# A change to a kernel

A Trainium2 kernel in Tile for eight cores. Each change is traced through the code before it is run; then its result is given, and at the end why.

## The reference

~~~python
import numpy as np
import jax
import jax.numpy as jnp
def _softmax(x, axis=-1):
    return jax.nn.softmax(x, axis=axis)
def _gelu(x):
    return jax.nn.gelu(x, approximate=True)
def _silu(x):
    return jax.nn.silu(x)
def _sigmoid(x):
    return jax.nn.sigmoid(x)
def _layernorm(x, axis=-1, eps=1e-05):
    m = jnp.mean(x, axis=axis, keepdims=True)
    v = jnp.var(x, axis=axis, keepdims=True)
    return (x - m) / jnp.sqrt(v + eps)
def _scatter_add(tgt, idx, src, axis=0):
    return tgt.at[idx].add(src)
def _segment_sum(src, seg, n):
    return jax.ops.segment_sum(src, seg, n)
kernel_name = 'mk_seq_postln_d1_jaxref_r8_ef3ef9'
def setup_float32(seed: int=0):
    np.random.seed(seed)
    _w = jnp.asarray
    def _L0_attn_setup():
        import jax, jax.numpy as jnp
        import numpy as np
        HIDDEN = 512
        NHQ = 32
        NHKV = 8
        HEAD_DIM = HIDDEN // NHQ
        THETA = 10000.0
        def _rope(x, theta_base):
            b, h, s, d = x.shape
            inv_freq = 1.0 / theta_base ** (jnp.arange(0, d, 2, dtype=jnp.float32)[:d // 2] / d)
            freqs = jnp.arange(s, dtype=jnp.float32)[:, None] * inv_freq[None, :]
            cos = jnp.cos(freqs).astype(x.dtype)
            sin = jnp.sin(freqs).astype(x.dtype)
            x1, x2 = (x[..., :d // 2], x[..., d // 2:])
            return jnp.concatenate([x1 * cos - x2 * sin, x2 * cos + x1 * sin], axis=-1)
        key = jax.random.key(0)
        ks = jax.random.split(key, 5)
        std = 1.0 / np.sqrt(HIDDEN)
        x = jax.random.normal(ks[0], (2, 256, HIDDEN), dtype=jnp.float32)
        Wq = jax.random.normal(ks[1], (HIDDEN, HIDDEN), dtype=jnp.float32) * std
        Wk = jax.random.normal(ks[2], (HIDDEN, NHKV * HEAD_DIM), dtype=jnp.float32) * std
        Wv = jax.random.normal(ks[3], (HIDDEN, NHKV * HEAD_DIM), dtype=jnp.float32) * std
        Wo = jax.random.normal(ks[4], (HIDDEN, HIDDEN), dtype=jnp.float32) * std
        return {'x': x, 'Wq': Wq, 'Wk': Wk, 'Wv': Wv, 'Wo': Wo}
    _L0_attn_in = _L0_attn_setup()
    def _L0_ffn_setup():
        import jax, jax.numpy as jnp
        import numpy as np
        TOP_K = 2
        key = jax.random.key(0)
        k0, k1, k2 = jax.random.split(key, 3)
        B, S, D, H, E = (4, 256, 512, 512, 8)
        sc = 1.0 / np.sqrt(D).astype(np.float32)
        x = jax.random.normal(k0, (B, S, D), dtype=jnp.float32)
        W_gate = jax.random.normal(k1, (D, E), dtype=jnp.float32) * sc
        b_gate = jnp.zeros((E,), dtype=jnp.float32)
        W_e = jax.random.normal(k2, (E, D, H), dtype=jnp.float32) * sc
        b_e = jnp.zeros((E, H), dtype=jnp.float32)
        return {'x': x, 'W_gate': W_gate, 'b_gate': b_gate, 'W_e': W_e, 'b_e': b_e}
    _L0_ffn_in = _L0_ffn_setup()
    _d = {'L0_attn_x': _L0_attn_in['x'], 'L0_attn_Wq': _L0_attn_in['Wq'], 'L0_attn_Wk': _L0_attn_in['Wk'], 'L0_attn_Wv': _L0_attn_in['Wv'], 'L0_attn_Wo': _L0_attn_in['Wo'], 'L0_ffn_W_gate': _L0_ffn_in['W_gate'], 'L0_ffn_b_gate': _L0_ffn_in['b_gate'], 'L0_ffn_W_e': _L0_ffn_in['W_e'], 'L0_ffn_b_e': _L0_ffn_in['b_e']}
    _x0 = _d['L0_attn_x']
    _d['L0_attn_x'] = jax.random.normal(jax.random.fold_in(jax.random.key(0), 1), (2, 1024, 512), dtype=_x0.dtype)
    del _x0
    return _d
def reference_float32(L0_attn_x, L0_attn_Wq, L0_attn_Wk, L0_attn_Wv, L0_attn_Wo, L0_ffn_W_gate, L0_ffn_b_gate, L0_ffn_W_e, L0_ffn_b_e):
    def _L0_attn_ref(x, Wq, Wk, Wv, Wo):
        import jax, jax.numpy as jnp
        import numpy as np
        HIDDEN = 512
        NHQ = 32
        NHKV = 8
        HEAD_DIM = HIDDEN // NHQ
        THETA = 10000.0
        def _rope(x, theta_base):
            b, h, s, d = x.shape
            inv_freq = 1.0 / theta_base ** (jnp.arange(0, d, 2, dtype=jnp.float32)[:d // 2] / d)
            freqs = jnp.arange(s, dtype=jnp.float32)[:, None] * inv_freq[None, :]
            cos = jnp.cos(freqs).astype(x.dtype)
            sin = jnp.sin(freqs).astype(x.dtype)
            x1, x2 = (x[..., :d // 2], x[..., d // 2:])
            return jnp.concatenate([x1 * cos - x2 * sin, x2 * cos + x1 * sin], axis=-1)
        b, s, _ = x.shape
        q_per_kv = NHQ // NHKV
        q = (x @ Wq).reshape(b, s, NHQ, HEAD_DIM).transpose(0, 2, 1, 3)
        k = (x @ Wk).reshape(b, s, NHKV, HEAD_DIM).transpose(0, 2, 1, 3)
        v = (x @ Wv).reshape(b, s, NHKV, HEAD_DIM).transpose(0, 2, 1, 3)
        q = _rope(q, THETA)
        k = _rope(k, THETA)
        qg = q.reshape(b, NHKV, q_per_kv, s, HEAD_DIM)
        scores = jnp.einsum('bkgqd,bkmd->bkgqm', qg, k) / np.sqrt(HEAD_DIM)
        causal = jnp.tril(jnp.ones((s, s), dtype=bool))
        scores = jnp.where(causal, scores, -jnp.inf)
        attn = jax.nn.softmax(scores, axis=-1)
        out = jnp.einsum('bkgqm,bkmd->bkgqd', attn, v)
        out = out.reshape(b, NHQ, s, HEAD_DIM).transpose(0, 2, 1, 3).reshape(b, s, HIDDEN)
        return out @ Wo
    def _L0_ffn_ref(x, W_gate, b_gate, W_e, b_e):
        import jax, jax.numpy as jnp
        import numpy as np
        TOP_K = 2
        logits = x @ W_gate + b_gate
        _, top_idx = jax.lax.top_k(logits, TOP_K)
        y_all = jax.nn.relu(jnp.einsum('bsd,edh->bseh', x, W_e) + b_e)
        y = jnp.take_along_axis(y_all, top_idx[..., None], axis=2)
        return y.mean(axis=2)
    x = L0_attn_x
    x = _layernorm(x + _L0_attn_ref(x, L0_attn_Wq, L0_attn_Wk, L0_attn_Wv, L0_attn_Wo), axis=-1)
    x = _layernorm(x + _L0_ffn_ref(x, L0_ffn_W_gate, L0_ffn_b_gate, L0_ffn_W_e, L0_ffn_b_e), axis=-1)
    return x
_drawn_inputs = setup_float32
def setup_float32(seed=0):
    import zlib
    import numpy as np
    out = dict(_drawn_inputs(seed))
    spreads = {'L0_ffn_b_gate': (0.0, 0.1), 'L0_ffn_b_e': (0.0, 0.1)}
    factors = {}
    for name, (base, spread) in spreads.items():
        noise = np.random.default_rng([zlib.crc32(name.encode()), seed]).standard_normal(out[name].shape)
        drawn = base * np.exp(spread * noise) if base else spread * noise
        out[name] = jnp.asarray(drawn.astype(out[name].dtype))
    for name, factor in factors.items():
        out[name] = (out[name] * factor).astype(out[name].dtype)
    return out
def setup_inputs():
    return {k: jnp.asarray(v).astype(jnp.bfloat16) for k, v in setup_float32(0).items()}
def reference(**inputs):
    out = reference_float32(**{k: v.astype(jnp.float32) for k, v in inputs.items()})
    return jax.tree.map(lambda v: v.astype(jnp.bfloat16), out)
~~~

## The kernel

This version passes the check below.

~~~python
from contextlib import ExitStack
import ml_dtypes
import numpy as np
import concourse.bass as bass
from concourse import mybir
from concourse.libnrt import PhysicalAddress, get_dma_mask_from_physical, logical_to_physical_core_id
BF = mybir.dt.bfloat16
F32 = mybir.dt.float32
F16 = mybir.dt.float16
ALU = mybir.AluOpType
ACTF = mybir.ActivationFunctionType
ENG = mybir.EngineType
AX = mybir.AxisListType
S, D, NH, NKV, HD, E = 1024, 512, 32, 8, 16, 8
P = 128
def input_shard_spec():
    return {"L0_attn_x": ("core_a", None, None)}
def _tables():
    inv = 1.0 / 10000.0 ** (np.arange(0, HD, 2, dtype=np.float32) / HD)
    fr = np.arange(S, dtype=np.float32)[:, None] * inv[None, :]
    cos, sin = np.cos(fr), np.sin(fr)
    cosf = np.concatenate([cos, cos], 1)
    sinf = np.concatenate([-sin, sin], 1)
    c = np.arange(256)
    kt = np.zeros((5, P, 256), np.float32)
    for i in range(5):
        tok = 4 * c + i if i < 4 else 4 * (32 * (c // 128) + c % 32) + c % 128 // 32
        for j in range(4):
            kt[i, 32 * j:32 * j + 16] = cosf[tok].T
            kt[i, 32 * j + 16:32 * j + 32] = sinf[tok].T
    qt = np.zeros((4, P, 2, 32), np.float32)
    for i in range(4):
        t = 4 * (128 * np.arange(2)[None, :] + np.arange(128)[:, None]) + i
        qt[i, :, :, :16] = cosf[t]
        qt[i, :, :, 16:] = sinf[t]
    m, j, r, g = np.ogrid[:64, :2, :4, :32]
    tm = np.stack([np.where(4 * (32 * j + g) + r <= 4 * m + i, 0.0, -1e30).reshape(64, 256) for i in range(4)])
    mk = np.zeros((4, P, 32), np.float32)
    for i in range(4):
        for r in range(4):
            for g in range(32):
                mk[i, 32 * r + g] = (4 * g + r <= 4 * np.arange(32) + i)
    return kt, qt.reshape(4, P, 64), mk, tm
def kernel(tc, ins, outs):
    nc = tc.nc
    x, out = ins["L0_attn_x"], outs[0]
    Wq, Wk, Wv, Wo = (ins["L0_attn_" + n] for n in ("Wq", "Wk", "Wv", "Wo"))
    Wg, bg, We, be = (ins["L0_ffn_" + n] for n in ("W_gate", "b_gate", "W_e", "b_e"))
    kt_np, qt_np, mk_np, tm_np = _tables()
    bfnp = ml_dtypes.bfloat16
    ktab_d = nc.inline_tensor(kt_np.astype(np.float16), name="ktab")
    qtab_d = nc.inline_tensor(qt_np.astype(np.float32), name="qtab")
    mask_d = nc.inline_tensor(mk_np.astype(bfnp), name="cmask")
    tmask_d = nc.inline_tensor(tm_np.astype(bfnp), name="tmaskd")
    nbe_d = nc.dram_tensor("nbe_dram", [E, D], BF)
    pid = nc.partition_id()
    ii = pid & 3
    b4 = pid & 4
    with ExitStack() as st:
        cst = st.enter_context(tc.sbuf_pool(name="cst", bufs=1))
        wk2 = st.enter_context(tc.sbuf_pool(name="wk2", bufs=2))
        ppool = st.enter_context(tc.sbuf_pool(name="pp", bufs=6))
        rpool = st.enter_context(tc.sbuf_pool(name="rp", bufs=6))
        psO = st.enter_context(tc.psum_pool(name="psO", bufs=1))
        psM = st.enter_context(tc.psum_pool(name="psM", bufs=3))
        st_ps = st.enter_context(ExitStack())
        pz = {"s": st_ps.enter_context(tc.psum_pool(name="psS", bufs=2))}
        idf = cst.tile([P, P + 64], BF, name="ident_sb")
        ident = idf[:, 0:P]
        fold = idf[:, P:P + 64]
        x_sb = cst.tile([64, 4, D], BF, name="x_sb")
        Wk_sb = cst.tile([P, 4, 128], BF, name="Wk_sb")
        Wv_sb = cst.tile([P, 4, 128], BF, name="Wv_sb")
        Wq_sb = cst.tile([P, 4, D], BF, name="Wq_sb")
        ktab = cst.tile([P, 2, 256], F16, name="ktab_sb")
        qtab = cst.tile([P, 2, 32], F32, name="qtab_sb")
        mask = cst.tile([P, 32], BF, name="mask_sb")
        xo = cst.tile([P, 2, D], BF, name="xo")
        ones = cst.tile([P, P], BF, name="ones")
        Wo_sb = cst.tile([P, 4, D], BF, name="Wo_sb")
        Wg_sb = cst.tile([P, 4, E], BF, name="Wg_sb")
        We_sb = cst.tile([P, E, 4, D], BF, name="We_sb")
        bgb = cst.tile([P, E], BF, name="bgb")
        bE = cst.tile([E, D], BF, name="bE")
        nbE = cst.tile([E, D], BF, name="nbE")
        nb2 = cst.tile([P, 4, D], BF, name="nb2")
        warm = cst.tile([P, 512], BF, name="warm")
        scr = cst.tile([P, 1], F32, name="scr")
        mhalf = cst.tile([P, 1], F32, name="mhalf")
        half = cst.tile([P, 1], F32, name="half")
        epsc = cst.tile([P, 1], F32, name="epsc")
        nc.vector.memset(warm[:], 0.0)
        nc.vector.memset(mhalf[:], -0.5)
        xon = x.rearrange("o (t p r) d -> t p (o r) d", t=2, p=P, r=4)
        Wqv = Wq.rearrange("(p k) n -> p k n", p=P)
        def load(eng, *which):
            for w in which:
                eng.dma_start(out=dmas[w][0], in_=dmas[w][1])
        dmas = dict(
            x=(x_sb[:].rearrange("p r d -> p (r d)"), x.rearrange("o (p r) d -> p (o r) d", r=4)[0:64]),
            Wk=(Wk_sb[:], Wk.rearrange("(p k) n -> p k n", p=P)),
            xo0=(xo[:, 0:1], xon[0][:, bass.ds(ii, 1), :]), xo1=(xo[:, 1:2], xon[1][:, bass.ds(ii, 1), :]),
            Wq0=(Wq_sb[:, :, 0:256], Wqv[:, :, 0:256]), Wq1=(Wq_sb[:, :, 256:512], Wqv[:, :, 256:512]),
            qtab=(qtab[:].rearrange("p t n -> p (t n)"), qtab_d[bass.ds(ii, 1), :, :].rearrange("o p n -> (o p) n")),
            kt0=(ktab[:, 1], ktab_d[4]), kto=(ktab[:, 0:1], ktab_d[bass.ds(ii, 1), :, :].rearrange("o p n -> p o n")),
            Wv=(Wv_sb[:], Wv.rearrange("(p k) n -> p k n", p=P)), Wo=(Wo_sb[:], Wo.rearrange("(p k) n -> p k n", p=P)),
            mask=(mask[:], mask_d[bass.ds(ii, 1), :, :].rearrange("o p n -> (o p) n")),
            Wg=(Wg_sb[:], Wg.rearrange("(p k) n -> p k n", p=P)), be=(bE[:], be[:, :]),
            bg=(bgb[:], bg.rearrange("(o e) -> o e", o=1).to_broadcast([P, E])))
        for e in range(E):
            dmas[f"We{e}"] = (We_sb[:, e], We[e].rearrange("(p k) n -> p k n", p=P))
        def warmup(n, wps=None):
            if wps is None:
                wps = psM.tile([P, 512], F32, name="wps", tag="m")[:]
            for i in range(n):
                nc.tensor.matmul(wps, lhsT=warm[:, 0:P], rhs=warm[:, 0:wps.free_size()], start=True, stop=True)
        Vaug = cst.tile([P, 8, 8, 32], BF, name="Vaug")
        WkE = cst.tile([P, 4, 8, 2, HD], BF, name="WkE")
        xT = cst.tile([P, 4, 2, P], BF, name="xT")
        xq = [cst.tile([P, 4, P], BF, name=f"xq{t}") for t in range(2)]
        KT0 = cst.tile([P, 2, 2, P], BF, name="KT0")
        kvm = [cst.tile([P, 3, 64 + 64 * i], BF, name=f"kvm{i}") for i in range(2)]
        kve = [cst.tile([P, 8, 3, 64 + 64 * i], BF, name=f"kve{i}") for i in range(2)]
        sel = [cst.tile([P, 3, 2 + 2 * i, P], BF, name=f"sel{i}") for i in range(2)]
        QT = [cst.tile([P, 2, 4, P], BF, name=f"QT{t}") for t in range(2)]
        WoC = cst.tile([P, 4, D], BF, name="WoC")
        mxd = cst.tile([P, 4, 64], BF, name="mxd")
        O_tok = [cst.tile([64, D], BF, name=f"O_tok{s}") for s in range(4)]
        wmean = cst.tile([P, 4], F32, name="wmean")
        pinv = cst.tile([P, 1], BF, name="pinv")
        ninv = cst.tile([P, 1], BF, name="ninv")
        xhl = cst.tile([P, 4], F32, name="xhl")
        wtree = cst.tile([P, 4, 512], F32, name="wtree")
        land = [cst.tile([64, 8, 2 if i == 0 else 1, D], BF, name=f"land{i}") for i in range(3)]
        groups = [list(range(8))]
        mine = cst.tile([1, 1], F32, name="mine")
        every = cst.tile([1, 8, 1], F32, name="every")
        good = cst.tile([1, 1], mybir.dt.int32, name="good")
        rcpA = cst.tile([64, 8, 16], F32, name="rcpA")
        nmask = cst.tile([P, 32], F32, name="nmask")
        tmask = cst.tile([64, 256], BF, name="tmask")
        shared = [l[:] for l in land]
        st_cc = st.enter_context(ExitStack())
        cc = st_cc.enter_context(tc.collective(replica_groups=groups, shared_outs=shared + [every[:]] + [k[:] for k in kve], sems=6))
        def key_rows(j, hf, hs):
            if j < 2:
                return KT0[hs, hf, j]
            return sel[0][hs, hf, j - 2] if j < 4 else sel[1][hs, hf, j - 4]
        def x_tr(r, act):
            ps = psM.tile([P, 4, 2, 64], BF, name="xps", tag="m")
            for k in range(4):
                for u in range(2):
                    nc.tensor.transpose(ps[:, k, u], x_sb[:, r + u, k::4], ident[0:64, 0:64])
            o = xT[:].rearrange("p k b (r g) -> p k r b g", r=4)
            eng = nc.scalar.copy if act else nc.vector.tensor_copy
            for u in range(2):
                eng(out=o[:, :, r + u], in_=ps[:, :, u].rearrange("p k (b g) -> p k b g", b=2))
        def xq_tr(t, act):
            ps = psM.tile([P, 4, P], BF, name="xqps", tag="m")
            for k in range(4):
                nc.tensor.transpose(ps[:, k], xo[:, t, k::4], ident)
            (nc.scalar.copy if act else nc.vector.tensor_copy)(out=xq[t][:], in_=ps[:])
        qps, qds = {}, {}
        def q_proj(t, f):
            qps[t, f] = psM.tile([P, 256], F32, name="qp", tag="m")
            for k in range(4):
                nc.tensor.matmul(qps[t, f][:], lhsT=xq[t][:, k], rhs=Wq_sb[:, k, 256 * f:256 * f + 256], start=k == 0, stop=k == 3)
        def q_rope(t, f):
            qa = wk2.tile([P, 16, HD], F32, name="qa")
            qb = wk2.tile([P, 16, HD], F32, name="qb")
            qd = qds[t, f] = wk2.tile([P, 4, 4, 2, HD], BF, name="qd")
            qpv = qps[t, f][:].rearrange("p (h d) -> p h d", h=16)
            cosb = qtab[:, t, 0:16].unsqueeze(1).to_broadcast([P, 16, HD])
            s0 = qtab[:, t, 16:24].unsqueeze(1).to_broadcast([P, 16, 8])
            s1 = qtab[:, t, 24:32].unsqueeze(1).to_broadcast([P, 16, 8])
            nc.vector.tensor_tensor(out=qa[:], in0=qpv, in1=cosb, op=ALU.mult)
            nc.vector.tensor_tensor(out=qb[:, :, 0:8], in0=qpv[:, :, 8:16], in1=s0, op=ALU.mult)
            nc.vector.tensor_tensor(out=qb[:, :, 8:16], in0=qpv[:, :, 0:8], in1=s1, op=ALU.mult)
            nc.vector.tensor_tensor(out=qd[:, :, :, 0, :].rearrange("p q j d -> p j q d"),
                                    in0=qa[:].rearrange("p (j q) d -> p j q d", j=4),
                                    in1=qb[:].rearrange("p (j q) d -> p j q d", j=4), op=ALU.add)
            qdf = qd[:].rearrange("p q j c d -> p (q j) c d")
            nc.vector.tensor_copy(out=qdf[:, :, 1, :], in_=qdf[:, :, 0, :])
        def q_tr(t, f, act):
            qtp = psM.tile([P, 4, P], BF, name="qtp", tag="m")
            qdv = qds[t, f][:].rearrange("p q j c d -> p q (j c d)")
            for q in range(4):
                nc.tensor.transpose(qtp[:, q], qdv[:, q], ident)
            (nc.scalar.copy if act else nc.vector.tensor_copy)(out=QT[t][:, f], in_=qtp[:])
        def k_proj(hf):
            kp = psM.tile([P, 256], F32, name="kp", tag="m")
            for k in range(4):
                nc.tensor.matmul(kp[:], lhsT=WkE[:, k, 4 * hf:4 * hf + 4].rearrange("p g c d -> p (g c d)"),
                                 rhs=xT[:, k].rearrange("p b q -> p (b q)"), start=k == 0, stop=k == 3)
            nc.vector.tensor_tensor(out=KT0[:, hf].rearrange("p b q -> p (b q)"), in0=kp[:], in1=ktab[:, 1], op=ALU.mult)
        def v_proj(act):
            vp = psM.tile([P, 2, 128], F32, name="vp", tag="m")
            for jb in range(2):
                for k in range(4):
                    nc.tensor.matmul(vp[:, jb], lhsT=xT[:, k, jb], rhs=Wv_sb[:, k], start=k == 0, stop=k == 3)
            (nc.scalar.copy if act else nc.vector.tensor_copy)(out=Vaug[:, 0:2, :, 0:16].rearrange("p j g d -> p (j g) d"),
                                                               in_=vp[:].rearrange("p j (g d) -> p (j g) d", g=8))
        def kv_own(t):
            n = 64 + 64 * t
            kp = psM.tile([P, 3, n], F32, name="kvp", tag="m")
            for c in range(3):
                for k in range(4):
                    w = WkE[:, k, 4 * c:4 * c + 4].rearrange("p g c d -> p (g c d)") if c < 2 else Wv_sb[:, k]
                    nc.tensor.matmul(kp[:, c], lhsT=w, rhs=xq[t][:, k, P - n:P], start=k == 0, stop=k == 3)
            tab = ktab[:, 0, 64 + 64 * t:128 + 128 * t].unsqueeze(1).to_broadcast([P, 2, n])
            nc.vector.tensor_tensor(out=kvm[t][:, 0:2], in0=kp[:, 0:2], in1=tab, op=ALU.mult)
            nc.scalar.copy(out=kvm[t][:, 2], in_=kp[:, 2])
            cc.remote_dma_broadcast_einops(kve[t][:], kvm[t][:], remote_sem=cc.sems[4 + t], repeat="R p c f -> S p R c f")
        def kv_take(t):
            cc.wait_inc(cc.sems[4 + t], 16, acquire=[kve[t][:]])
            src = kve[t][:, bass.ds(b4, 4)].rearrange("p r c (b g) -> p (c b) r g", g=32)
            nc.vector.tensor_copy(out=sel[t][:].rearrange("p c b (r g) -> p (c b) r g", r=4), in_=src)
        def v_tr(t, act):
            n = 2 + 2 * t
            ps = psM.tile([P, n, P], BF, name="vtp", tag="m")
            for b in range(n):
                nc.tensor.transpose(ps[:, b], sel[t][:, 2, b], ident)
            (nc.scalar.copy if act else nc.vector.tensor_copy)(out=Vaug[:, n:2 * n, :, 0:16].rearrange("p j g d -> p (j g) d"),
                                                               in_=ps[:].rearrange("p j (g d) -> p (j g) d", g=8))
        wsrc = [Wo_sb[:]]
        def wo_mean(part):
            for i in range(1) if part == 0 else range(1, 9):
                n = 256 >> i
                nxt = wtree[:, :, 512 - 2 * n:512 - n]
                nc.gpsimd.tensor_tensor(out=nxt, in0=wsrc[0][:, :, 0:n], in1=wsrc[0][:, :, n:2 * n], op=ALU.add)
                wsrc[0] = nxt
            if part:
                nc.gpsimd.tensor_scalar(out=wmean[:], in0=wsrc[0].rearrange("p k o -> p (k o)"), scalar1=1.0 / D, scalar2=None, op0=ALU.mult)
        def wo_center(k):
            nc.gpsimd.tensor_tensor(out=WoC[:, k:k + 2], in0=Wo_sb[:, k:k + 2], in1=wmean[:, k:k + 2].unsqueeze(2).to_broadcast([P, 2, D]), op=ALU.subtract)
        def x_mean():
            mp = psM.tile([P, 4], F32, name="mp", tag="m")
            for s in range(4):
                for h in range(2):
                    for k in range(4):
                        nc.tensor.matmul(mp[64 * h:64 * h + 64, s:s + 1], lhsT=xq[s // 2][:, k, 64 * (s % 2):64 * (s % 2) + 64], rhs=ninv[:],
                                         start=k == 0, stop=k == 3)
            hi = wk2.tile([P, 4], BF, name="xhi")
            nc.vector.tensor_copy(out=hi[:], in_=mp[:])
            nc.vector.tensor_copy(out=xhl[0:64], in_=hi[0:64])
            nc.vector.tensor_tensor(out=xhl[64:128], in0=mp[64:128], in1=hi[64:128], op=ALU.subtract)
            nc.gpsimd.tensor_tensor(out=mxd[:], in0=fold.unsqueeze(1).to_broadcast([P, 4, 64]),
                                    in1=xhl[:].unsqueeze(2).to_broadcast([P, 4, 64]), op=ALU.mult)
        pts, OTt = {}, {}
        def diag_mask(eng, pt):
            pm = pt[:, :, :, 0:128].rearrange("p u q (b n) -> p (u q) b n", b=2)[:, :, :, 0:32]
            eng.tensor_tensor(out=pm, in0=pm, in1=mask[:].unsqueeze(1).unsqueeze(1).to_broadcast([P, 8, 2, 32]), op=ALU.mult)
        def scores(g, on_dve=False):
            s, hf, pr = g
            t, h = divmod(s, 2)
            q0 = 64 * h
            dgl = pr == s
            nB = 32 if dgl else 64
            w = 64 + nB
            sps = []
            for jp in range(2):
                sp = pz["s"].tile([P, 2, 512], F32, name="sp", tag="s")
                spv = sp[:, :, 0:4 * w].rearrange("p u (q n) -> p u q n", q=4)
                sps.append(spv)
                for b in range(2):
                    j = 2 * pr + b
                    o0, n = (0, 64) if b == 0 else (64, nB)
                    for u in range(2):
                        jj = 2 * jp + u
                        nc.tensor.matmul(spv[:, u, :, o0:o0 + n], lhsT=key_rows(j, hf, slice(32 * jj, 32 * jj + 32)),
                                         rhs=QT[t][32 * jj:32 * jj + 32, hf, :, q0 + 64 - n:q0 + 64], start=True, stop=True)
            pts[g] = []
            for jp in range(2):
                pt = ppool.tile([P, 2, 4, 128], BF, name="pt")
                nc.scalar.activation(out=pt[:, :, :, 0:w], in_=sps[jp], func=ACTF.Exp, scale=0.25)
                if dgl and not on_dve and jp == 0:
                    diag_mask(nc.gpsimd, pt)
                pts[g].append(pt)
        def pv(g):
            s, hf, pr = g
            nB = 32 if pr == s else 64
            if hf == 0 and pr == 0:
                OTt[s] = psO.tile([P, 2, 4, 64], F32, name="OTs")
            OT = OTt[s][:, hf]
            for b in range(2):
                j = 2 * pr + b
                o0, n = (0, 64) if b == 0 else (64, nB)
                for jj in range(4):
                    nc.tensor.matmul(OT[32 * jj:32 * jj + 32, :, 64 - n:64], lhsT=Vaug[:, j, 4 * hf + jj, :],
                                     rhs=pts[g][jj // 2][:, jj % 2, :, o0:o0 + n], start=j == 0, stop=j == 2 * s + 1)
        def o_fin(s, hf, act):
            ots = wk2.tile([P, 4, 64], BF, name="ots")
            (nc.scalar.copy if act else nc.vector.tensor_copy)(out=ots[:], in_=OTt[s][:, hf])
            def rest():
                otp = psM.tile([64, 4, 4, 32], BF, name="otp", tag="m")
                for q in range(4):
                    nc.tensor.transpose(otp[:, q].rearrange("p j c -> p (j c)"), ots[:, q], ident)
                rcp = rcpA[:, 2 * s + hf].rearrange("p (q j o) -> p q j o", q=4, o=1)
                nc.vector.reciprocal(out=rcp, in_=otp[:, :, :, 16:17])
                ov = O_tok[s][:].rearrange("p (f j q d) -> p f q j d", f=2, j=4, q=4)
                nc.vector.tensor_tensor(out=ov[:, hf], in0=otp[:, :, :, 0:16], in1=rcp.to_broadcast([64, 4, 4, 16]), op=ALU.mult)
            return rest
        def ffn(blk, tail):
            segs = (blk,)
            W = 64
            nz = E // 2
            outs_ = [slice(0, 64), slice(64, P)]
            y2 = land[0][:, 0, blk] if blk < 2 else land[blk - 1][:, 0, 0]
            v = {}
            def a():
                o2 = psM.tile([P, 4, W], BF, name="o2", tag="m")
                for i, s in enumerate(segs):
                    for k in range(4):
                        nc.tensor.transpose(o2[:, k, 64 * i:64 * i + 64], O_tok[s][:, k::4], ident[0:64, 0:64])
                v["OTn"] = wk2.tile([P, 4, W], BF, name="OTn")
                (nc.scalar.copy if tail else nc.vector.tensor_copy)(out=v["OTn"][:], in_=o2[:])
                v["sT"] = psM.tile([P, 4, W], F32, name="sT", tag="m")
            def wS():
                warmup(2, v["sT"][:].rearrange("p k w -> p (k w)"))
            def b():
                sT = v["sT"]
                for i, s in enumerate(segs):
                    cs = slice(64 * i, 64 * i + 64)
                    own = slice(64 * (s % 2), 64 * (s % 2) + 64)
                    nc.tensor.matmul(sT[:, :, cs], lhsT=ones[:], rhs=mxd[:, s].unsqueeze(1).to_broadcast([P, 4, 64]), start=i == 0, stop=False)
                    for k in range(4):
                        nc.tensor.matmul(sT[:, k, cs], lhsT=xo[own, s // 2, k::4], rhs=ident[own, own], start=False, stop=False)
                for k in range(4):
                    for c in range(4):
                        nc.tensor.matmul(sT[:, k], lhsT=WoC[:, c, k::4], rhs=v["OTn"][:, c], start=False, stop=k == 3 and c == 3)
                xh = v["xh"] = wk2.tile([P, 2, 4, W], BF, name="xh")
                nc.vector.tensor_copy(out=xh[:, 0], in_=sT[:])
                v["sq"] = wk2.tile([P, 4, W], BF, name="sq")
                if tail:
                    nc.scalar.activation(out=v["sq"][:], in_=xh[:, 0], func=ACTF.Square)
                else:
                    nc.gpsimd.tensor_tensor(out=v["sq"][:], in0=xh[:, 0], in1=xh[:, 0], op=ALU.mult)
                nc.vector.tensor_tensor(out=xh[:, 1], in0=sT[:], in1=xh[:, 0], op=ALU.subtract)
            def gate():
                lp = v["lp"] = psM.tile([P, E + 1], F32, name="lp", tag="m")
                for k in range(4):
                    for hs in outs_:
                        nc.tensor.matmul(lp[hs, E:E + 1], lhsT=v["sq"][:, k], rhs=pinv[:], start=k == 0, stop=False)
                for a_ in range(2):
                    for k in range(4):
                        for hs in outs_:
                            nc.tensor.matmul(lp[hs, 0:E], lhsT=v["xh"][:, a_, k], rhs=Wg_sb[:, k], start=False, stop=a_ == 1 and k == 3)
                sd = v["sd"] = wk2.tile([P, 1], F32, name="sd")
                if tail:
                    nc.scalar.activation(out=sd[:], in_=lp[:, E:E + 1], func=ACTF.Sqrt, bias=epsc[:])
                else:
                    ve = wk2.tile([P, 1], F32, name="ve")
                    nc.vector.tensor_scalar(out=ve[:], in0=lp[:, E:E + 1], scalar1=1e-5, scalar2=None, op0=ALU.add)
                    nc.gpsimd.tensor_tensor(out=sd[:], in0=ve[:], in1=half[:], op=ALU.pow)
            def lg():
                lg = v["lg"] = wk2.tile([P, E], F32, name="lg")
                nc.vector.scalar_tensor_tensor(out=lg[:], in0=bgb[:], scalar=v["sd"][:], in1=v["lp"][:, 0:E], op0=ALU.mult, op1=ALU.add)
            def top2():
                lg = v["lg"]
                m8 = wk2.tile([P, 8], F32, name="m8")
                nc.vector.max(out=m8[:], in_=lg[:])
                nc.vector.memset(m8[:, 2:8], 3.0e38)
                lr = wk2.tile([P, E], F32, name="lr")
                nc.vector.match_replace(out=lr[:], in_to_replace=m8[:], in_values=lg[:], imm_value=-3.0e38)
                w = wk2.tile([P, E], F32, name="w")
                nc.vector.tensor_tensor(out=w[:], in0=lg[:], in1=lr[:], op=ALU.not_equal)
                v["wb"] = wk2.tile([W, E], BF, name="wb")
                nc.vector.tensor_scalar(out=v["wb"][:], in0=w[0:W], scalar1=v["sd"][0:W], scalar2=0.5, op0=ALU.mult, op1=ALU.mult)
                dg = v["dg"] = wk2.tile([P, nz, W], BF, name="dg")
                for h, hs in enumerate(outs_):
                    nc.gpsimd.tensor_tensor(out=dg[hs], in0=hfold[hs].unsqueeze(1).to_broadcast([64, 4, 64]),
                                            in1=w[hs, h::2].unsqueeze(2).to_broadcast([64, 4, 64]), op=ALU.mult)
            def z(p):
                if tail:
                    zp = pz["z"].tile([P, D], F32, name="zz", tag="z")[:]
                else:
                    zp = psM.tile([P, D], F32, name="zp", tag="m")
                for k in range(4):
                    for h, hs in enumerate(outs_):
                        nc.tensor.matmul(zp[hs], lhsT=v["xh"][:, 0, k], rhs=We_sb[:, len(outs_) * p + h, k], start=k == 0, stop=k == 3)
                v["z", p] = zp if tail else zp[:]
            def r(p):
                v["r", p] = rpool.tile([P, D], BF, name="r")
                nc.vector.scalar_tensor_tensor(out=v["r", p][:], in0=nb2[:, p], scalar=v["sd"][:], in1=v["z", p],
                                               op0=ALU.mult, op1=ALU.max)
            def y(p):
                nc.tensor.matmul(v["yp"][:], lhsT=v["dg"][:, p], rhs=v["r", p][:], start=False, stop=p == nz - 1)
            def wbias():
                wtp = psM.tile([E, W], BF, name="wtp", tag="m")
                nc.tensor.transpose(wtp[:], v["wb"][:], ident[0:W, 0:W])
                wT = v["wT"] = wk2.tile([E, W], BF, name="wT")
                nc.vector.tensor_copy(out=wT[:], in_=wtp[:])
            def y0():
                yp = v["yp"] = psM.tile([W, D], F32, name="yp", tag="m")
                nc.tensor.matmul(yp[:], lhsT=v["wT"][:], rhs=bE[:], start=True, stop=False)
                for k in range(4):
                    nc.tensor.matmul(yp[:, k::4], lhsT=v["xh"][:, 0, k], rhs=ident, start=False, stop=False)
            def fin():
                yp = v["yp"]
                bs = wk2.tile([W, 6], F32, name="bs")
                mv = v["mv"] = wk2.tile([W, 2], F32, name="mv")
                v2 = wk2.tile([W, 1], F32, name="v2")
                rs = v["rs"] = wk2.tile([W, 1], F32, name="rs")
                if tail:
                    nc.vector.bn_stats(out=bs[:], in_=yp[:])
                    nc.vector.bn_aggr(out=mv[:], in_=bs[:])
                    nc.scalar.activation(out=v2[:], in_=mv[:, 1:2], func=ACTF.Sqrt, bias=v["e2"][0:W])
                    nc.vector.reciprocal(out=rs[:], in_=v2[:])
                else:
                    ysb = v["yp"] = wk2.tile([W, D], F32, name="ysb")
                    nc.scalar.copy(out=ysb[:], in_=yp[:])
            def fin1():
                mv = v["mv"]
                bs = wk2.tile([W, 6], F32, name="bs")
                nc.vector.bn_stats(out=bs[:], in_=v["yp"][:])
                nc.vector.bn_aggr(out=mv[:], in_=bs[:])
                e2()
                v2 = wk2.tile([W, 1], F32, name="v2")
                nc.vector.tensor_tensor(out=v2[:], in0=mv[:, 1:2], in1=v["e2"][0:W], op=ALU.add)
                nc.gpsimd.tensor_tensor(out=v["rs"][:], in0=v2[:], in1=mhalf[0:W], op=ALU.pow)
            def e2():
                v["e2"] = wk2.tile([P, 1], F32, name="e2")
                nc.vector.scalar_tensor_tensor(out=v["e2"][:], in0=v["sd"][:], scalar=1e-5, in1=v["sd"][:], op0=ALU.mult, op1=ALU.mult)
            def fin2():
                nc.vector.tensor_scalar(out=y2, in0=v["yp"][:], scalar1=v["mv"][:, 0:1], scalar2=v["rs"][:], op0=ALU.subtract, op1=ALU.mult)
            L = lambda f, *a_: (lambda: f(*a_))
            d = dict(e2=e2, lg=lg, wS=wS, a=a, b=b, gate=gate, top2=top2, wbias=wbias, y0=y0, fin=fin, fin1=fin1, fin2=fin2)
            for p in range(nz):
                d.update({f"z{p}": L(z, p), f"r{p}": L(r, p), f"c{p}": L(y, p)})
            return d
        ov = out.rearrange("b (c i) d -> b c i d", i=4)
        def send(k, cc, last):
            for arm in tc.SwitchCoreId([ENG.Pool, ENG.SP] + ([ENG.Activation] if last else []), n=128):
                rank = arm.logical % 8
                phys = [logical_to_physical_core_id(arm.logical - rank + r, arm.node_id_4) for r in range(8)]
                inc = sum(bin(get_dma_mask_from_physical(phys[r], phys[0])).count("1") for r in range(1, 8))
                if rank == 0:
                    cc.wait_entry_barrier(synchronizes=[land[k][:]])
                    cc.wait_inc(cc.sems[k], inc, acquire=[land[k][:]])
                    for b in range(2):
                        for u in range(land[k].shape[2]):
                            c0 = 64 * (k + 1) if k else 64 * u
                            (nc.scalar if last and b else nc.sync).dma_start(out=ov[b, c0:c0 + 64], in_=land[k][:, 4 * b:4 * b + 4, u])
                else:
                    dst = PhysicalAddress.from_phys(logical_to_physical_core_id(arm.logical - rank, arm.node_id_4))
                    cc.remote_dma(land[k][:, rank], land[k][:, 0], remote_sem=cc.sems[k], pid=dst.pnc, routing_id=dst.rid,
                                  dma_engine_mask=get_dma_mask_from_physical(arm.pa.phys, dst.phys))
        def flag():
            cl = wk2.tile([64, 8, 16], F32, name="cl")
            okb = wk2.tile([64, 8, 16], BF, name="okb")
            nc.vector.tensor_scalar(out=cl[:], in0=rcpA[:], scalar1=1e-30, scalar2=1e25, op0=ALU.max, op1=ALU.min)
            nc.vector.tensor_tensor(out=okb[:], in0=cl[:], in1=rcpA[:], op=ALU.is_equal)
            fps = psO.tile([1, 128], F32, name="OTs")
            nc.tensor.matmul(fps[:], lhsT=ones[0:64, 0:1], rhs=okb[:].rearrange("p a b -> p (a b)"), start=True, stop=True)
            nc.vector.tensor_reduce(out=mine[:], in_=fps[:], op=ALU.add, axis=AX.X)
            cc.remote_dma_broadcast_einops(every[:], mine[:], remote_sem=cc.sems[3], repeat="R p f -> S p R f")
        def spread():
            cc.wait_inc(cc.sems[3], 16, acquire=[every[:]])
            tot = wk2.tile([1, 1], F32, name="tot")
            nc.vector.tensor_reduce(out=tot[:], in_=every[:].rearrange("p a b -> p (a b)"), op=ALU.add, axis=AX.X)
            nc.vector.tensor_copy(out=good[:], in_=tot[:])
        def row_max(s, hf):
            t, h = divmod(s, 2)
            mx = wk2.tile([64, 4, 4, 1], F32, name="mx")
            for q in range(4):
                for jj in range(4):
                    hs = slice(32 * jj, 32 * jj + 32)
                    sp = pz["s"].tile([64, 2, 512], F32, name="sp", tag="s")
                    nk = 2 * s + 2
                    for j in range(nk):
                        nc.tensor.matmul(sp[:, j // 4, 128 * (j % 4):128 * (j % 4) + 128], lhsT=QT[t][hs, hf, q, 64 * h:64 * h + 64],
                                         rhs=key_rows(j, hf, hs), start=True, stop=True)
                    spf = sp[:].rearrange("p a b -> p (a b)")
                    nc.vector.tensor_tensor(out=spf[:, 256 * s:256 * s + 256], in0=spf[:, 256 * s:256 * s + 256], in1=tmask[:], op=ALU.add)
                    nc.vector.tensor_reduce(out=mx[:, q, jj], in_=spf[:, 0:256 * s + 256], op=ALU.max, axis=AX.X)
            mt = wk2.tile([64, 4, 4, 32], BF, name="mt")
            nc.vector.memset(mt[:], 0.0)
            nc.vector.tensor_scalar(out=mx[:], in0=mx[:], scalar1=-1.0, scalar2=None, op0=ALU.mult)
            for c in range(3):
                nc.vector.tensor_copy(out=mt[:, :, :, c:c + 1], in_=mx[:])
                if c < 2:
                    nc.vector.tensor_tensor(out=mx[:], in0=mx[:], in1=mt[:, :, :, c:c + 1], op=ALU.subtract)
            mp = psM.tile([P, 4, 64], BF, name="mrp", tag="m")
            for q in range(4):
                nc.tensor.transpose(mp[:, q], mt[:, q].rearrange("p j c -> p (j c)"), ident[0:64, 0:64])
            mrows = wk2.tile([P, 4, 64], BF, name="mrows")
            nc.vector.tensor_copy(out=mrows[:], in_=mp[:])
            return mrows
        def safe_scores(g, mrows):
            s, hf, pr = g
            t, h = divmod(s, 2)
            q0 = 64 * h
            dgl = pr == s
            nB = 32 if dgl else 64
            pts[g] = []
            for jp in range(2):
                sp = pz["s"].tile([P, 2, 512], F32, name="sp", tag="s")
                spv = sp[:].rearrange("p u (q n) -> p u q n", q=4)
                for u in range(2):
                    hs = slice(64 * jp + 32 * u, 64 * jp + 32 * u + 32)
                    for b in range(2):
                        o0, n = (0, 64) if b == 0 else (64, nB)
                        nc.tensor.matmul(spv[:, u, :, o0:o0 + n], lhsT=key_rows(2 * pr + b, hf, hs), rhs=QT[t][hs, hf, :, q0 + 64 - n:q0 + 64],
                                         start=b == 0, stop=False)
                        nc.tensor.matmul(spv[:, u, :, o0:o0 + n], lhsT=ones[hs], rhs=mrows[hs, :, 64 - n:64], start=False, stop=b == 1)
                    if dgl:
                        for b in range(2):
                            pm = spv[:, u, :, 64 * b:64 * b + 32]
                            nc.vector.tensor_tensor(out=pm, in0=pm, in1=nmask[:].unsqueeze(1).to_broadcast([P, 4, 32]), op=ALU.add)
                pt = ppool.tile([P, 2, 4, 128], BF, name="pt")
                for b in range(2):
                    cs = slice(64 * b, 64 * b + (64 if b == 0 else nB))
                    nc.scalar.activation(out=pt[:, :, :, cs], in_=spv[:, :, :, cs], func=ACTF.Exp, scale=0.25)
                pts[g].append(pt)
        def safe():
            nc.sync.dma_start(out=tmask[:], in_=tmask_d[bass.ds(ii, 1), :, :].rearrange("o p n -> (o p) n"))
            nc.vector.tensor_scalar(out=nmask[:], in0=mask[:], scalar1=1.0, scalar2=1e30, op0=ALU.subtract, op1=ALU.mult)
            with tc.psum_pool(name="psS2", bufs=2) as pz["s"], tc.collective(replica_groups=groups, shared_outs=shared, sems=3) as c2:
                for s in range(4):
                    for hf in range(2):
                        mrows = row_max(s, hf)
                        for pr in range(s + 1):
                            safe_scores((s, hf, pr), mrows)
                            pv((s, hf, pr))
                        o_fin(s, hf, True)()
                for k in range(4):
                    p = ffn(k, False)
                    for n in "a wS b gate lg top2 wbias y0 z0 r0 c0 z1 r1 c1 z2 r2 c2 z3 r3 c3 fin fin1 fin2".split():
                        p[n]()
                    if k:
                        send(k - 1, c2, False)
        def guard():
            v = nc.values_load(good[0:1, 0:1], min_val=0, max_val=65536)
            with tc.If(v != 65536):
                safe()
        hfold = cst.tile([P, 64], BF, name="hfold")
        grp = [(s, hf, pr) for s in range(4) for hf in range(2) for pr in range(s + 1)]
        F = [ffn(k, k == 3) for k in range(4)]
        plan = {}
        def pro(slot, *items):
            plan.setdefault(slot, []).extend([lambda f=f, a=a: f(*a) for f, *a in items])
        def ff(slot, k, names):
            plan.setdefault(slot, []).extend([F[k][n] for n in names.split()])
        pro("0a", (v_proj, True), (q_proj, 1, 0), (wo_center, 0), (wo_center, 2))
        pro("0b", (q_rope, 1, 0))
        pro("1x", (kv_take, 0))
        pro("1a", (v_tr, 0, False), (q_proj, 1, 1), (warmup, 1))
        pro("2a", (x_mean,), (q_rope, 1, 1), (q_tr, 1, 0, False), (warmup, 2))
        ff("2a", 0, "a")
        pro("3a", (q_tr, 1, 1, False), (warmup, 1))
        pro("4x", (kv_take, 1))
        for slot, k, names in (
                ("3a", 0, "b"), ("4a", 0, "z0 gate"), ("4b", 0, "lg r0 top2"), ("5a", 0, "z1 r1"),
                ("6a", 0, "wbias z2 r2"), ("6a", 1, "a"), ("7a", 0, "z3 r3"), ("8a", 1, "b"), ("9a", 0, "y0 c0 c1 c2 c3 fin"), ("9b", 0, "fin1"),
                ("10a", 1, "z0 gate"), ("10b", 1, "lg r0 top2"), ("11a", 1, "z1 r1"), ("11b", 0, "fin2"),
                ("12a", 1, "wbias z2 r2"), ("12a", 2, "a"), ("13a", 1, "z3 r3"), ("13a", 2, "b"), ("14a", 1, "y0 c0 c1 c2 c3 fin"), ("14b", 1, "fin1"),
                ("15a", 2, "z0 gate"), ("15b", 2, "lg r0 top2"), ("16a", 2, "z1 r1"), ("16b", 1, "fin2"),
                ("17a", 2, "wbias"), ("18a", 2, "z2")):
            ff(slot, k, names)
        pro("5a", (v_tr, 1, False))
        with tc.manual_schedule(engines={ENG.PE, ENG.Activation, ENG.DVE, ENG.Pool, ENG.SP}):
            load(nc.scalar, "x", "Wq0", "Wk")
            load(nc.sync, "xo0", "qtab", "kt0", "kto", "xo1", "Wq1", "be", "mask")
            nc.gpsimd.memset(ident, 1.0)
            nc.gpsimd.affine_select(out=ident, in_=ident, pattern=[[1, P]], compare_op=ALU.is_equal, fill=0.0, base=0, channel_multiplier=-1)
            for h in range(2):
                hs = slice(64 * h, 64 * h + 64)
                nc.gpsimd.tensor_copy(out=fold[hs], in_=ident[hs, hs])
            nc.scalar.activation(out=scr[:], in_=mhalf[:], func=ACTF.Exp)
            load(nc.scalar, "Wv")
            nc.gpsimd.memset(Vaug[:, :, :, 16:32], 1.0)
            nc.gpsimd.memset(ones[:], 1.0)
            nc.gpsimd.memset(half[:], 0.5)
            nc.gpsimd.memset(epsc[:], 1e-5)
            nc.gpsimd.memset(ninv[:], -1.0 / D)
            nc.gpsimd.memset(pinv[:], 1.0 / D)
            warmup(6)
            nc.gpsimd.tensor_scalar(out=hfold[:], in0=fold, scalar1=0.5, scalar2=None, op0=ALU.mult)
            wkv = Wk_sb[:].rearrange("p k (g d) -> p (k g) d", g=8)
            we_ = WkE[:].rearrange("p k g c d -> p (k g) c d")
            nc.gpsimd.tensor_copy(out=we_[:, :, 0, :], in_=wkv)
            nc.vector.tensor_copy(out=we_[:, :, 1, 0:8], in_=wkv[:, :, 8:16])
            nc.vector.tensor_copy(out=we_[:, :, 1, 8:16], in_=wkv[:, :, 0:8])
            load(nc.sync, "Wo")
            x_tr(0, False)
            x_tr(2, True)
            xq_tr(0, False)
            warmup(2)
            q_proj(0, 0)
            q_rope(0, 0)
            k_proj(0)
            kv_own(0)
            xq_tr(1, True)
            q_proj(0, 1)
            q_tr(0, 0, True)
            scores(grp[0], True)
            wo_mean(0)
            q_rope(0, 1)
            k_proj(1)
            kv_own(1)
            q_tr(0, 1, False)
            wo_mean(1)
            load(nc.sync, "Wg", "bg")
            nc.vector.tensor_scalar(out=nbE[:], in0=bE[:], scalar1=-1.0, scalar2=None, op0=ALU.mult)
            nc.sync.dma_start(out=nbe_d[:, :], in_=nbE[:])
            load(nc.sync, "We0", "We1")
            nbv = nbe_d[:, :].rearrange("(q h) n -> h q n", h=2)
            for h in range(2):
                nc.sync.dma_start(out=nb2[64 * h:64 * h + 64], in_=nbv[h:h + 1].to_broadcast([64, 4, D]))
            load(nc.sync, *[f"We{e}" for e in range(2, E)])
            rest = []
            on_dve = (0, 1, 5, 11, 15, 19)
            for i, g in enumerate(grp[:-1]):
                s, hf, pr = g
                scores(grp[i + 1], i + 1 in on_dve)
                if pr == s:
                    if i in on_dve:
                        diag_mask(nc.vector, pts[g][0])
                    diag_mask(nc.vector, pts[g][1])
                for f in plan.get(f"{i}x", []) + rest + plan.get(f"{i}a", []):
                    f()
                pv(g)
                rest = [o_fin(s, hf, True)] if pr == s else []
                for f in plan.get(f"{i}b", []):
                    f()
        def run(k, names):
            for n in names.split():
                F[k][n]()
        with tc.manual_schedule(engines={ENG.PE, ENG.Activation, ENG.DVE}):
            diag_mask(nc.vector, pts[grp[-1]][0])
            diag_mask(nc.vector, pts[grp[-1]][1])
            send(0, cc, False)
            st_ps.close()
            pz["z"] = st_ps.enter_context(tc.psum_pool(name="psZ", bufs=4, reuse_waits="tile"))
            run(2, "r2 z3")
            pv(grp[-1])
            run(2, "r3")
            rest = o_fin(3, 1, True)
            nc.scalar.activation(out=scr[:], in_=epsc[:], func=ACTF.Sqrt)
            run(2, "y0 c0")
            rest()
            run(2, "c1 c2 c3")
            run(3, "a")
            flag()
            run(2, "fin")
            run(3, "wS b")
            run(2, "fin1")
            run(3, "z0 gate z1 z2 lg r0 top2")
            run(3, "wbias r1 r2 z3 y0 c0 c1 e2 r3 c2 c3")
            run(2, "fin2")
            send(1, cc, False)
            run(3, "fin fin2")
            send(2, cc, True)
            spread()
            st_ps.close()
            st_cc.close()
        guard()
~~~

## The check

Each version is built for the chip and then run in the instruction-level simulator with its race detector on. The run must end, and the outputs must be finite and agree with the reference within bounds. A version can fail by a data race, a semaphore race, a deadlock, NaN or inf, wrong values, a read of memory that it has not written, or a refusal by the build. The simulator fills memory that was never written with NaN and refuses most reads of bytes that still belong to an earlier tile. Tile gives a tile its slot at its first write; tiles of one tag take their slots in the order in which the code first writes them, while other ready work may be reordered; a deadlock over slots is found when the kernel is built.

## Change 1, to the kernel above

~~~diff
--- before.py
+++ after.py
@@ -48,9 +48,9 @@
     Wg, bg, We, be = (ins["L0_ffn_" + n] for n in ("W_gate", "b_gate", "W_e", "b_e"))
     kt_np, qt_np, mk_np, tm_np = _tables()
     bfnp = ml_dtypes.bfloat16
-    ktab_d = nc.inline_tensor(kt_np.astype(np.float16), name="ktab")
-    qtab_d = nc.inline_tensor(qt_np.astype(np.float32), name="qtab")
-    mask_d = nc.inline_tensor(mk_np.astype(bfnp), name="cmask")
+    tab_d = nc.inline_tensor(np.concatenate([
+        kt_np[:4].astype(np.float16).view(np.uint16), np.broadcast_to(kt_np[4:].astype(np.float16).view(np.uint16), (4, P, 256)),
+        mk_np.astype(bfnp).view(np.uint16), qt_np.astype(np.float32).view(np.uint16)], 2).view(np.float16), name="tables")
     tmask_d = nc.inline_tensor(tm_np.astype(bfnp), name="tmaskd")
     nbe_d = nc.dram_tensor("nbe_dram", [E, D], BF)
     pid = nc.partition_id()
@@ -72,9 +72,10 @@
         Wk_sb = cst.tile([P, 4, 128], BF, name="Wk_sb")
         Wv_sb = cst.tile([P, 4, 128], BF, name="Wv_sb")
         Wq_sb = cst.tile([P, 4, D], BF, name="Wq_sb")
-        ktab = cst.tile([P, 2, 256], F16, name="ktab_sb")
-        qtab = cst.tile([P, 2, 32], F32, name="qtab_sb")
-        mask = cst.tile([P, 32], BF, name="mask_sb")
+        tab = cst.tile([P, 672], F16, name="tab_sb")
+        ktab = tab[:, 0:512].rearrange("p (t n) -> p t n", t=2)
+        mask = tab[:, 512:544].bitcast(BF)
+        qtab = tab[:, 544:672].bitcast(F32).rearrange("p (t n) -> p t n", t=2)
         xo = cst.tile([P, 2, D], BF, name="xo")
         ones = cst.tile([P, P], BF, name="ones")
         Wo_sb = cst.tile([P, 4, D], BF, name="Wo_sb")
@@ -101,10 +102,8 @@
             Wk=(Wk_sb[:], Wk.rearrange("(p k) n -> p k n", p=P)),
             xo0=(xo[:, 0:1], xon[0][:, bass.ds(ii, 1), :]), xo1=(xo[:, 1:2], xon[1][:, bass.ds(ii, 1), :]),
             Wq0=(Wq_sb[:, :, 0:256], Wqv[:, :, 0:256]), Wq1=(Wq_sb[:, :, 256:512], Wqv[:, :, 256:512]),
-            qtab=(qtab[:].rearrange("p t n -> p (t n)"), qtab_d[bass.ds(ii, 1), :, :].rearrange("o p n -> (o p) n")),
-            kt0=(ktab[:, 1], ktab_d[4]), kto=(ktab[:, 0:1], ktab_d[bass.ds(ii, 1), :, :].rearrange("o p n -> p o n")),
+            tab=(tab[:], tab_d[bass.ds(ii, 1), :, :].rearrange("o p n -> (o p) n")),
             Wv=(Wv_sb[:], Wv.rearrange("(p k) n -> p k n", p=P)), Wo=(Wo_sb[:], Wo.rearrange("(p k) n -> p k n", p=P)),
-            mask=(mask[:], mask_d[bass.ds(ii, 1), :, :].rearrange("o p n -> (o p) n")),
             Wg=(Wg_sb[:], Wg.rearrange("(p k) n -> p k n", p=P)), be=(bE[:], be[:, :]),
             bg=(bgb[:], bg.rearrange("(o e) -> o e", o=1).to_broadcast([P, E])))
         for e in range(E):
@@ -249,7 +248,7 @@
         pts, OTt = {}, {}
         def diag_mask(eng, pt):
             pm = pt[:, :, :, 0:128].rearrange("p u q (b n) -> p (u q) b n", b=2)[:, :, :, 0:32]
-            eng.tensor_tensor(out=pm, in0=pm, in1=mask[:].unsqueeze(1).unsqueeze(1).to_broadcast([P, 8, 2, 32]), op=ALU.mult)
+            eng.tensor_tensor(out=pm, in0=pm, in1=mask.unsqueeze(1).unsqueeze(1).to_broadcast([P, 8, 2, 32]), op=ALU.mult)
         def scores(g, on_dve=False):
             s, hf, pr = g
             t, h = divmod(s, 2)
@@ -506,7 +505,7 @@
                     if dgl:
                         for b in range(2):
                             pm = spv[:, u, :, 64 * b:64 * b + 32]
-                            nc.vector.tensor_tensor(out=pm, in0=pm, in1=nmask[:].unsqueeze(1).to_broadcast([P, 4, 32]), op=ALU.add)
+                            nc.vector.tensor_tensor(out=pm, in0=pm, in1=nmask.unsqueeze(1).to_broadcast([P, 4, 32]), op=ALU.add)
                 pt = ppool.tile([P, 2, 4, 128], BF, name="pt")
                 for b in range(2):
                     cs = slice(64 * b, 64 * b + (64 if b == 0 else nB))
@@ -514,7 +513,7 @@
                 pts[g].append(pt)
         def safe():
             nc.sync.dma_start(out=tmask[:], in_=tmask_d[bass.ds(ii, 1), :, :].rearrange("o p n -> (o p) n"))
-            nc.vector.tensor_scalar(out=nmask[:], in0=mask[:], scalar1=1.0, scalar2=1e30, op0=ALU.subtract, op1=ALU.mult)
+            nc.vector.tensor_scalar(out=nmask[:], in0=mask, scalar1=1.0, scalar2=1e30, op0=ALU.subtract, op1=ALU.mult)
             with tc.psum_pool(name="psS2", bufs=2) as pz["s"], tc.collective(replica_groups=groups, shared_outs=shared, sems=3) as c2:
                 for s in range(4):
                     for hf in range(2):
@@ -560,14 +559,13 @@
         pro("5a", (v_tr, 1, False))
         with tc.manual_schedule(engines={ENG.PE, ENG.Activation, ENG.DVE, ENG.Pool, ENG.SP}):
             load(nc.scalar, "x", "Wq0", "Wk")
-            load(nc.sync, "xo0", "qtab", "kt0", "kto", "xo1", "Wq1", "be", "mask")
+            load(nc.sync, "xo0", "tab", "Wv", "xo1", "Wq1")
             nc.gpsimd.memset(ident, 1.0)
             nc.gpsimd.affine_select(out=ident, in_=ident, pattern=[[1, P]], compare_op=ALU.is_equal, fill=0.0, base=0, channel_multiplier=-1)
             for h in range(2):
                 hs = slice(64 * h, 64 * h + 64)
                 nc.gpsimd.tensor_copy(out=fold[hs], in_=ident[hs, hs])
             nc.scalar.activation(out=scr[:], in_=mhalf[:], func=ACTF.Exp)
-            load(nc.scalar, "Wv")
             nc.gpsimd.memset(Vaug[:, :, :, 16:32], 1.0)
             nc.gpsimd.memset(ones[:], 1.0)
             nc.gpsimd.memset(half[:], 0.5)
@@ -600,7 +598,7 @@
             kv_own(1)
             q_tr(0, 1, False)
             wo_mean(1)
-            load(nc.sync, "Wg", "bg")
+            load(nc.sync, "be", "Wg", "bg")
             nc.vector.tensor_scalar(out=nbE[:], in0=bE[:], scalar1=-1.0, scalar2=None, op0=ALU.mult)
             nc.sync.dma_start(out=nbe_d[:, :], in_=nbE[:])
             load(nc.sync, "We0", "We1")
~~~

### Trace

1. The diff, hunk by hunk.
 - DRAM tables: `ktab_d`, `qtab_d` and `mask_d` become one `tab_d`, concatenated on axis 2 as 16-bit words and viewed as float16.
 - SBUF: tiles `ktab`, `qtab` and `mask` become views of one tile `tab` of [P, 672] F16.
 - `dmas`: four entries (`qtab`, `kt0`, `kto`, `mask`) become one entry, `tab`.
 - `diag_mask`: `mask[:]` becomes `mask`.
 - `safe_scores`: `nmask[:].unsqueeze(1)` becomes `nmask.unsqueeze(1)`.
 - `safe`: `in0=mask[:]` becomes `in0=mask`.
 - Load lists: the sync queue gets `xo0, tab, Wv, xo1, Wq1`; `Wv` leaves the scalar queue; `be` moves to just before `Wg`.
 No PSUM bank or explicit semaphore is altered.

2. Shapes of the table. `kt_np[:4]` is (4,128,256). `kt_np[4:]` is (1,128,256), which broadcasts legally to (4,128,256). `mk_np` is (4,128,32), and bf16 viewed as uint16 keeps 32 columns. `_tables` returns `qt.reshape(4, P, 64)`; float32 viewed as uint16 doubles the last axis to 128, and `astype` leaves a contiguous array for the view. The sum is 256+256+32+128 = 672, equal to the tile width. The final `.view(np.float16)` keeps the count.

3. Does each view find its own columns?
 - `ktab = tab[:, 0:512]` split t=2: t=0 is columns 0 to 255, the rows of core `ii`; t=1 is columns 256 to 511, row set 4. The old code filled `ktab[:, 1]` from `ktab_d[4]` and `ktab[:, 0:1]` from `ktab_d[ii]`, so the halves agree.
 - `mask` is 512:544, 32 words, read as BF: 32 values.
 - `qtab` is 544:672, 128 words, read as F32: 64 values, split t=2, n=32. The source order is (t, 32), the same as the old `p t n -> p (t n)`.
 The three views are disjoint and cover the tile.

4. Is any view misaligned? The mask starts at byte 512*2 = 1024 within the row, and qtab at 544*2 = 1088, which is 4*272. The Trainium skill's SBUF page requires a start at a multiple of the element size, here 2 and 4 bytes. Tile slots are padded to multiples of 32 bytes, so the base does not break this. Slices inside qtab such as `qtab[:, t, 24:32]` step in 4-byte elements. Alignment holds.

5. The DMA. `tab_d[bass.ds(ii, 1), :, :].rearrange("o p n -> (o p) n")` is [128, 672]; the output is [128, 672] F16. `ii = pid & 3` is 0 to 3 and the table has four rows. Source and destination are both F16, so no cast is asked of the SP queue, which is hardware descriptor generation and cannot cast. Each row is 1344 contiguous bytes. The operation is legal.

6. Can the float16 label put NaN in play? Low halves of the float32 cos and sin words can have float16 patterns of 0x7c01 to 0x7fff. Nothing reads those words as float16: `q_rope` reads them through `qtab`, an F32 view, and the only F16 readers are `ktab[:, 1]` in `k_proj` and `ktab[:, 0, ...]` in `kv_own`, both within columns 0 to 511. The only accessor under the F16 name is the plain copy, which moves the same bytes. Whether a checker looks at values inside a copy is not in the printed lines, so it leaves some risk but no finding.

7. Who writes the bytes before the first read? All consumers are traced after `load(nc.sync, "xo0", "tab", ...)`, among them `q_rope(0, 0)`, `k_proj(0)`, `kv_own(0)`, and `diag_mask` in the main loop. The views come from tile `tab`, so a read-after-write dependency on its one DMA is recorded. `kv_own` reads `ktab[:, 0, 64 + 64 * t:128 + 128 * t]`: for t=0 64:128, n=64; for t=1 128:256, n=128. These lie inside 0:256. `safe` reads `mask` later still, and `tab` is in `cst` with bufs=1, never reused.

8. Types and engines of the new operands. `diag_mask` on gpsimd and vector reads `pt` and `mask`, both SBUF; `mask` is [P,32] and two unsqueezes followed by the broadcast to [P,8,2,32] are as before. `k_proj` multiplies PSUM F32 by an F16 SBUF operand, one PSUM input only. `q_rope` reads PSUM and an F32 SBUF view. Start partition is 0 throughout.

9. Queue moves. `Wv` is now on SP, third. Its first readers, `kv_own(0)` with `Wv_sb[:, k]` and `v_proj` in slot "0a", come after it in the text. `xo1` and `Wq1` follow; `xq_tr(1, True)` and `q_proj(0, 1)` come later, as does the `Wq_sb[:, :, 256:512]` read. `be` is loaded immediately before `Wg`, then `nc.vector.tensor_scalar(out=nbE[:], in0=bE[:]...)` reads it, then SP stores `nbE`. Can SP and DVE wait on each other? SP issues `be` before the store that waits on DVE, and DVE waits only on `be`; nothing before `be` on SP depends on `nbE`. No cycle. The other reader of `bE`, `y0` in slot "9a", is later still. The store to `nbe_d` and its read-back into `nb2` are unaltered.

10. Removed waits. The four old DMAs carried only dependencies that Tile generates; no printed `wait_inc` counts them. The collective's `cc.sems` 0 to 5 are untouched.

11. Space. The old tiles took 1024 + 256 + 64 = 1344 bytes per partition; `tab` takes 1344. No growth.

12. `nmask.unsqueeze(1)` calls the method on the tile rather than on `nmask[:]`. `guard` traces `safe()` under `tc.If` at build time, so the line is executed as Python in every build. The bytes are unaffected: `nmask[:]` is still written by `tensor_scalar` in `safe`, and [P,32] broadcasts to [P,4,32]. If a tile lacks the method, the build stops here. Elsewhere the kernel uses `land[k].shape` on a tile, but every `unsqueeze` is on a slice, so the printed lines do not settle it. It remains a build risk and is not a demonstrated fault.

13. Other leftovers of old names. `ktab[:, 1]`, `ktab[:, 0, a:b]` and `qtab[:, t, a:b]` index views of three dimensions as they did tiles. In `kv_own` a local `tab` shadows the outer one, and no closure reads the outer `tab` there. The views were formed earlier and the `dmas` dict holds `tab[:]` already. No name `mask_d`, `qtab_d` or `kt0` remains in use.

14. Weighing. Layout, alignment, ordering and queue dependencies all close. Two doubts remain, both about unseen behaviour: `nmask.unsqueeze` on a bare tile at build, met first, and float16 NaN patterns inside a copy. The riskiest new access is the F32 read of `qtab` out of an F16 tile, closed by `qtab = tab[:, 544:672].bitcast(F32)` at byte 1088 with the float32 words placed last in the concatenation. The forecast is a pass, with a build refusal as the main alternative.

Verdict before the run: it passes the check (chance of passing: 66 in 100).

### Result

The version produced NaN or inf.

~~~text
concourse.bass_interp.WorkerFailure: Worker process crashed during simulation: 1 (exit code 1), 2 (exit code 1), 3 (exit code 1), 4 (exit code 1), 5 (exit code 1), 6 (exit code 1), 7 (exit code 1), 8 (exit code 1)
Worker 1 raised bass_rust.NonfiniteError: tables has 316 nan elements, 0.3673735119047619%
(The other workers' errors are in this exception's `raised`, and on stderr.)
~~~

## Trying a fix

Worker 1 reports 316 nan elements in `tables`. 316 is 0.36737% of 86016 = 128 * 672, one core's slice `tab_d[bass.ds(ii, 1), :, :]`, so the load itself is what meets them. `.view(np.float16)` labels all words float16, including the halves of the float32 values from `qt_np`; a low half with an all-ones exponent and a nonzero fraction is a float16 NaN. Step 6 named these patterns and left the copy open. The repair must keep one DMA while giving its words a label without NaN. As float32, the `qt_np` words are true values; a pair of `kt_np` halves has an upper half of magnitude at most 0x3c00, and a mask pair at most 0x3f80. Both ends of the DMA need that label, since SP cannot cast.

~~~diff
--- before.py
+++ after.py
@@ -51,5 +51,5 @@
     tab_d = nc.inline_tensor(np.concatenate([
         kt_np[:4].astype(np.float16).view(np.uint16), np.broadcast_to(kt_np[4:].astype(np.float16).view(np.uint16), (4, P, 256)),
-        mk_np.astype(bfnp).view(np.uint16), qt_np.astype(np.float32).view(np.uint16)], 2).view(np.float16), name="tables")
+        mk_np.astype(bfnp).view(np.uint16), qt_np.astype(np.float32).view(np.uint16)], 2).view(np.float32), name="tables")
     tmask_d = nc.inline_tensor(tm_np.astype(bfnp), name="tmaskd")
     nbe_d = nc.dram_tensor("nbe_dram", [E, D], BF)
@@ -103,5 +103,5 @@
             xo0=(xo[:, 0:1], xon[0][:, bass.ds(ii, 1), :]), xo1=(xo[:, 1:2], xon[1][:, bass.ds(ii, 1), :]),
             Wq0=(Wq_sb[:, :, 0:256], Wqv[:, :, 0:256]), Wq1=(Wq_sb[:, :, 256:512], Wqv[:, :, 256:512]),
-            tab=(tab[:], tab_d[bass.ds(ii, 1), :, :].rearrange("o p n -> (o p) n")),
+            tab=(tab[:].bitcast(F32), tab_d[bass.ds(ii, 1), :, :].rearrange("o p n -> (o p) n")),
             Wv=(Wv_sb[:], Wv.rearrange("(p k) n -> p k n", p=P)), Wo=(Wo_sb[:], Wo.rearrange("(p k) n -> p k n", p=P)),
             Wg=(Wg_sb[:], Wg.rearrange("(p k) n -> p k n", p=P)), be=(bE[:], be[:, :]),
~~~

Source and destination become [128, 336] float32, still 1344 bytes a row, with every segment boundary at an even 16-bit column, so no value is split. All words are finite under that label, and the compute views keep their own types and bytes. The new risk is a bitcast as a DMA destination, or a checker that judges the tile by its F16 declaration. The build already accepted a widening bitcast for `qtab`, so a pass is likely. Chance of passing: 88 in 100.

The patched version passed the check.

The run confirms that the float32 label on both ends of the load clears the message and that the results agree with the reference; the patched version was not run on a chip. The patch only quiets the check: the same 1344 bytes per row are copied, and every later view reads what it read before. The single load is kept and nothing of the change is given up. It relies on these tables' values, since other contents could be NaN as float32.

## Why change 1 failed

The rule follows from the message and the passing run: the simulator refuses a load whose source is NaN in the dtype under which the load reads it, even where the data is only being copied. Before the change each table was declared and loaded in its own dtype, in which all its values are finite. The load raised the message: the percentage gives 86016 elements, one core's slice, and the load is the only instruction that reads `tab_d`. The passing run also shows that a tile declared F16 may take those words through an F32 view.

About 2046 of 65536 float16 patterns are NaN, so the 128*64 = 8192 lower halves of one core's `qt_np` words suggest roughly 256, the order of the count seen.

On a chip the load is an uncast copy and `q_rope` reads those bytes as F32, so only the checker objects.

The trace in hindsight. Step 6 had the cause in hand and dropped it: "Nothing reads those words as float16". The load itself, `tab=(tab[:], tab_d[bass.ds(ii, 1), :, :]...)`, reads all 672 columns under the float16 label. The step then called the copy "no finding", although it had left open whether a checker looks at the values inside one.

It also made no count. With 8192 lower halves per core and about 3 % of patterns being NaN, hundreds were to be expected, so a checker that looks at copies was bound to fire. The stated check already listed NaN among the failures. The step's range 0x7c01 to 0x7fff also left out the negative patterns 0xfc01 to 0xffff.

Step 14 ranked a build refusal as the main alternative. It also named the F32 read of `qtab` as the riskiest new access; that read is sound and unchanged in the patched version, while step 5 had passed the load as legal after weighing index range, shape, cast and contiguous rows, but not the values under the label. The doubt of step 12, `nmask.unsqueeze(1)`, is unfounded: the failing version got as far as simulation, and the patched version keeps that line.

To carry over. When tables of several dtypes are packed into one tensor, check whether the words of each, read under the float dtype in which the load reads the tensor, can be NaN or inf. The simulator may reject them at the load although every later use bitcasts them back; a carrier dtype under which all of the packed words are finite avoids this.
